# A change to a kernel

A Trainium2 kernel in raw Bass. Each change is traced through the code before it is run; then its result is given, and at the end why.

## The kernel

This version passes the check below. Parts that the changes do not touch are left out, as marked.

~~~python
import concourse.bass as bass
from concourse import mybir
from contextlib import ExitStack
class Steps:
    def __init__(self, sem, names):
        self.sem, self.names = sem, names.split()
    def at(self, round_, name=None):
        n = len(self.names) if name is None else self.names.index(name) + 1
        return round_ * len(self.names) + n
def mixed_layer(nc, x, ctx_in, decay, bonus, gate_w, gate_b, ew1, eb1, ew2, eb2, sw1, sb1, sw2, sb2, out):
    f32, f32r, bf16 = mybir.dt.float32, mybir.dt.float32r, mybir.dt.bfloat16
    i32, u32 = mybir.dt.int32, mybir.dt.uint32
    ALU, ACT, AX = mybir.AluOpType, mybir.ActivationFunctionType, mybir.AxisListType
    P = 128
    B, T, D = x.shape
    E, _, HR = ew1.shape
    S_EXP, _, HS = sw1.shape
    GB = 4
    NQ = B // GB
    TT = 32
    TB = T // TT
    NT = NQ * TB
    QT = GB * T
    NTOK = B * T
    KC = D // P
    CB = D // 32
    CW = CB + KC
    CPS = HS // P
    CH = S_EXP * CPS
    NCH = NQ * CH
# ... lines 31 to 37 left out
    RING = 3
# ... lines 39 to 45 left out
    TH = T // 2
    TS = TH + 1
# ... lines 48 to 56 left out
    xn_dram = nc.dram_tensor("xn_rows", (NTOK, D), f32, kind="Internal").ap()
    table_dram = nc.dram_tensor("slot_table", (TROWS * P, 1), i32, kind="Internal").ap()
    y_dram = nc.dram_tensor("expert_rows", (SLOT_TILES * P, D), f32, kind="Internal").ap()
    keep_dram = nc.dram_tensor("rows_kept", (2, P, TB * D), f32, kind="Internal").ap()
# ... lines 61 to 63 left out
    top = ExitStack()
    with top:
        def sb(name, shape, dt=f32, where=top):
            return where.enter_context(nc.sbuf_tensor(name, shape, dt))
        def sem(name):
            return top.enter_context(nc.semaphore(name))
        token_mem = ExitStack()
        xs = sb("xs", [P, 2, 2, KC, QT], f32r, token_mem)
        xhi, xlo = xs[:, :, 0], xs[:, :, 1]
        X2 = sb("X2", [P, NQ, TB, D], where=token_mem)
        token_mem.close()
        early_mem = ExitStack()
        xf = sb("xf", [P, KC, HQ], where=early_mem)
        pw_a = sb("pw_a", [P, 3, 2, D], where=early_mem)
        sb("tokens_and_first_rows", [P, 2 * KC * QT + 2 * TB * D], where=early_mem)
        pw_b = sb("pw_b", [P, 4, 2, D], where=early_mem)
        early_mem.close()
        EH = E // 2
        last_tokens = 2 * KC * QT
        raw_mem = ExitStack()
        sb("tokens_kept_raw", [P, last_tokens], where=raw_mem)
        e2raw = sb("e2raw", [P, E, D], where=raw_mem)
        raw_mem.close()
        low_mem = ExitStack()
        sb("tokens_kept", [P, last_tokens], where=low_mem)
        e2lo = sb("e2lo", [P, E, D], f32r, low_mem)
        low_mem.close()
        sb("tokens_and_rows", [P, 2 * last_tokens + NQ * TB * D])
        first_mem = ExitStack()
        sb("early_rows", [P, RING, QT], where=first_mem)
        grow0 = sb("grow0", [P, KC, T], where=first_mem)
        boost0 = sb("boost0", [P, KC, T], where=first_mem)
        keep1 = sb("keep1", [P, CB, T1], where=first_mem)
        vp2 = sb("vp2", [P, 2, CB, TT], where=first_mem)
        sb("low_rows", [P, 2 * RING * QT - 2 * KC * T - CB * T1 - 2 * D], where=first_mem)
        pw_c = sb("pw_c", [P, 2, RING, D], where=first_mem)
        first_mem.close()
        ring_mem = ExitStack()
        hf = sb("hf", [P, RING, QT], where=ring_mem)
        hhi = sb("hhi", [P, RING, QT], f32r, ring_mem)
        hlo = sb("hlo", [P, RING, QT], f32r, ring_mem)
        w2hi = sb("w2hi", [P, RING, D], f32r, ring_mem)
        w2lo = sb("w2lo", [P, RING, D], f32r, ring_mem)
        w2_raw = sb("w2_raw", [P, RING, D], where=ring_mem)
        w1hi = sb("w1hi", [P, RING, KC, P], f32r, ring_mem)
        w1lo = sb("w1lo", [P, RING, KC, P], f32r, ring_mem)
        w1_raw = sb("w1_raw", [P, RING, KC, P], where=ring_mem)
        ring_mem.close()
        routed_mem = ExitStack()
        xgT = sb("xgT", [P, 2, KC, P], where=routed_mem)
        e1 = sb("e1", [P, 3, KC, P], where=routed_mem)
        xg_more = sb("xg_more", [P, 4, D], where=routed_mem)
        sb("shared_rows", [P, KC * P], where=routed_mem)
        rf = sb("rf", [P, RB, P], where=routed_mem)
        rhi = sb("rhi", [P, RB, P], f32r, routed_mem)
        ysb = sb("ysb", [P, YB, D], where=routed_mem)
        rlo = sb("rlo", [P, 2, P], f32r, routed_mem)
        routed_mem.close()
        sb("rings", [P, 9 * RING * D])
        ident = sb("ident", [P, P])
# ... lines 124 to 133 left out
        wu = sb("wu", [2 * CW, GB, 32])
        wuT = sb("wuT", [P, 2 * CW])
        w_neg = sb("w_neg", [P, CW])
        w_pos = sb("w_pos", [P, CW])
        w_down = sb("w_down", [P, CW])
        uw = sb("uw", [P, CW])
        cap_uw = sb("cap_uw", [P, CW])
        cap = sb("cap", [P, 1])
        shift = sb("shift", [P, 1])
        carry = sb("carry", [P, 2])
# ... lines 144 to 153 stand in the diff
        st6 = sb("st6", [P, TB, 6])
        mv = sb("mv", [P, TB, 2])
        veps = sb("veps", [P, TB])
        rstd = sb("rstd", [P, TB])
        logits = sb("logits", [P, TB, E])
        gates = sb("gates", [P, TB, E])
        gmax = sb("gmax", [P, TB])
        gsum = sb("gsum", [P, TB])
        grec = sb("grec", [P, TB])
        gt = sb("gt", [P, E])
# ... lines 164 to 187 left out
        zero_mem = ExitStack()
        zero_i = sb("zero_i", [P, (TROWS * P) // P], i32, zero_mem)
        zero_mem.close()
        bias_s = sb("bias_s", [P, D])
        wkv_mem = ExitStack()
        kn = sb("kn", [P, TB, D], where=wkv_mem)
        vin = sb("vin", [P, TB, D], where=wkv_mem)
        grow = sb("grow", [P, CB, T], where=wkv_mem)
        boost = sb("boost", [P, CB, T], where=wkv_mem)
        keep = sb("keep", [P, CB, TS], where=wkv_mem)
        ek = sb("ek", [P, CB, TH], where=wkv_mem)
        vp = sb("vp", [P, CB, TH], where=wkv_mem)
        es = sb("es", [P, CB, TS], where=wkv_mem)
        ev = sb("ev", [P, CB, TS], where=wkv_mem)
        qq = sb("qq", [P, CB, TS], where=wkv_mem)
        pp = sb("pp", [P, CB, TS], where=wkv_mem)
        den = sb("den", [P, CB, TH], where=wkv_mem)
        num = sb("num", [P, CB, TH], where=wkv_mem)
# ... lines 206 to 211 stand in the diff
        weights_mem.close()
        yg = sb("yg", [P, NQ, 2, TB, D])
        rvT = sb("rvT", [1, P], i32)
        NS = SLOT_TILES + 8
        xrow = sb("xrow", [P, NS], i32)
        bslot = sb("bslot", [P, NS])
        slot_mem = ExitStack()
        cmp = sb("cmp", [P, E, TPE], where=slot_mem)
        rv = sb("rv", [P, P], where=slot_mem)
        ohT = sb("ohT", [64, P], where=slot_mem)
# ... lines 222 to 225 left out
        slot_mem.close()
        xg = sb("xg", [P, 4, D])
# ... lines 228 to 230 left out
        acc = [top.enter_context(nc.psum_tensor(f"acc{i}", [P, D], f32)) for i in range(TB)]
        up = [top.enter_context(nc.psum_tensor(f"up{i}", [P, QT], f32)) for i in range(RING)]
        misc = top.enter_context(nc.psum_tensor("misc", [P, 512], f32))
        RANK0 = 256
        t_bank = [misc, up[0]]
# ... lines 236 to 239 left out
        def part(buf, i):
            return flat(buf[:])[:, D * (i % 2):D * (i % 2) + D].rearrange("p (c t) -> p c t", t=TT)
        def state(buf):
            return flat(buf[:])[:, 0:CB * T1].rearrange("p (c t) -> p c t", t=T1)
# ... lines 244 to 260 left out
        x_bank = [misc, misc, acc[2], misc]
# ... lines 262 to 281 left out
        gexp, xhi_ok, bias_in, bias_ok, s_in, bst = sem("gexp"), sem("xhi_ok"), sem("bias_in"), sem("bias_ok"), sem("s_in"), sem("bst")
        uw_ps = sem("uw_ps")
        xT_ps, gate_ps, lg_ps, rank_ps = sem("xT_ps"), sem("gate_ps"), sem("lg_ps"), sem("rank_ps")
        b1_ps, cnt_ps, rv_ps, ids_ps, bs_ps = sem("b1_ps"), sem("cnt_ps"), sem("rv_ps"), sem("ids_ps"), sem("bs_ps")
        b1_ok = sem("b1_ok")
        ln1 = Steps(sem("ln1"), "s0 s1 s2 s3 a0 a1 a2 a3 veps n0 n1 n2 n3")
        early1 = Steps(sem("early1"), "s a veps")
        kn_ok = sem("kn_ok")
        early2 = Steps(sem("early2"), "s a veps")
        tab = Steps(sem("tab"), "wu neg pos down uw cap")
        boost_arg = sem("boost_arg")
        tabs0 = Steps(sem("tabs0"), "keep grow boost")
        rec0 = Steps(sem("rec0"), "ln rec")
        tabs = Steps(sem("tabs"), "grow relu boost keep")
        wt = Steps(sem("wt"), "tk tv")
        wkv0 = Steps(sem("wkv0"), "es cq sq h hv den ev cp sp num nt nr y")
        wkv = Steps(sem("wkv"), "es h ev hv cq sq den cp sp num nt nr y ty")
# ... lines 299 to 304 stand in the diff
        pcon = Steps(sem("pcon"), "ramp id0 tri0 id tri ie eb thr ip tok stage z")
        cph = Steps(sem("cph"), "cnt cmp nt tend fin etile move es ctiles ts trow0 rve eq trow oh tri mul shift row")
        tvec = Steps(sem("tvec"), "rvT ohT idf xrow bs")
        pst, cz = sem("pst"), sem("cz")
        rT, rup, ry = sem("rT"), sem("rup"), sem("ry")
        r2hi, r2lo = sem("r2hi"), sem("r2lo")
        r1, rxc, rhh, rff, rhl, rye = sem("r1"), sem("rxc"), sem("rhh"), sem("rff"), sem("rhl"), sem("rye")
        yst = [sem(f"yst{i}") for i in range(YB)]
        comb1, comb2s = sem("comb1"), sem("comb2s")
        block = top.enter_context(nc.Block())
# ... lines 315 to 319 left out
        def chunk_of(c):
            i = c % CH
# ... lines 322 to 334 left out
        def tokens(c):
            return slice(HQ, QT) if late_half(c) else slice(0, QT)
        def last_schedule(step, head, tile, late, final, extra):
            c0 = CH * (NQ - 1)
# ... lines 339 to 354 left out
        e2_order = [e for k in range(CH) for e in e2_at(k)]
        def schedule(q, step, head, half, mid, tile, late=None, final=None, extra=lambda k: None):
            eng = step.engine
            c0 = CH * q
# ... lines 359 to 386 left out
            assert at == c0 + CH
# ... lines 388 to 399 left out
        def _(sp):
# ... lines 401 to 422 left out
            def load_tiles(tiles):
                rows = slice(tiles[0], tiles[-1] + 1)
                for g in range(GB):
                    sp.dma_start(X2[32 * g:32 * g + 32, 0, rows], xq[0, g, :, rows]).then_inc(x_tile[tiles[0]], 16)
            def load_values(tiles):
                rows = slice(tiles[0], tiles[-1] + 1)
                for g in range(GB):
                    sp.dma_start(vin[32 * g:32 * g + 32, rows], vq[0, g, :, rows]).then_inc(v_tile[tiles[0]], 16)
            def load_pre(p):
                sp.dma_start(early_w1(p).rearrange("p (k h) -> p k h", k=KC),
# ... lines 433 to 438 left out
            sp.dma_start(gw_f[:], gate_w.rearrange("(k p) e -> p k e", p=P)).then_inc(c_in, 16)
            sp.dma_start(gb_b[:], gate_b.rearrange("(o e) -> o e", o=1).broadcast_to([P, E])).then_inc(c_in, 16)
            sp.dma_start(b1_rows[:], sb1.rearrange("s (n h) -> (s n) h", h=P)).then_inc(c_in, 16)
# ... lines 442 to 445 left out
            for e, row in ((0, bias_s[:]), (1, bias_g[:, 0])):
                sp.dma_start(row, sb2[e:e + 1].broadcast_to([P, D])).then_inc(s_in, 16)
# ... lines 448 to 451 left out
            for c in range(CH):
# ... lines 453 to 455 left out
                if c == CH // 4:
                    load_rows(2)
                if c == CH - 6:
                    load_ctx(2)
            for q in range(1, NQ):
                last = q == NQ - 1
                c0 = CH * q
                chunks = HOLD - c0 if last else CH
# ... lines 464 to 466 left out
                if last:
# ... lines 468 to 470 left out
                    sp.wait_ge(gate_ps, NQ - 1)
# ... lines 472 to 474 left out
                rounds = 1 + E // 4 if last else (chunks - 3) // 3
# ... lines 476 to 480 left out
                if last:
# ... lines 482 to 496 left out
                for n in range(3 * rounds, chunks):
                    load_w2(c0 + n, c0 + n, n)
                    load_w1(c0 + n + 3, c0 + n + 3, (n + 3) % CH)
            for c in (HOLD, HOLD + 1):
                load_w2(c, c, c % CH)
# ... lines 502 to 504 left out
            for c in range(HOLD, NCH):
                if c >= HOLD + 2:
                    load_w2(c, c, c % CH)
                if c + 3 < NCH:
                    load_w1(c + 3, c + 3, (c + 3) % CH)
# ... lines 510 to 525 left out
        def _(pe):
# ... lines 527 to 530 left out
            def up_product(c, static, q):
# ... lines 532 to 537 left out
                for k in range(KC):
                    last = splits(up[slot][:, tok], (w1hi[:, slot, k], w1lo[:, slot, k]),
                                  (xhi[:, par, k, tok], xlo[:, par, k, tok]), k == 0, k == KC - 1)
                last.then_inc(up_done, 1)
# ... lines 542 to 544 left out
            def routed_T(s):
# ... lines 546 to 548 left out
                for k in range(KC):
                    last = nc.tensor.transpose(t_bank[i][:, P * k:P * k + P], gathered(s)[:, P * k:P * k + P],
                                               ident[:])
                last.then_inc(rT, 1)
# ... lines 553 to 558 left out
            class step:
                engine = pe
                def __new__(cls, c, static=None):
                    static = c if static is None else static
                    q, n = static // CH, static % CH
                    slot = static % RING
                    ahead = static + 2
                    new_block = isinstance(c, int) and ahead % CH == 0 and ahead < NCH
                    more = not isinstance(c, int) or ahead < HOLD or c >= HOLD and ahead < NCH
                    if more and not new_block:
                        up_product(c + 2, ahead, ahead // CH)
# ... lines 570 to 585 left out
                    ends = isinstance(c, int) and n == CH - 1
                    for t in tiles:
                        last = nc.tensor.matmul(acc[t][:], hlo[:, slot, P * t:P * t + P], w2hi[:, slot],
                                                start=False,
                                                stop=ends or isinstance(c, int) and c == HOLD - 1
                                                and acc[t] in y_bank)
                    last.then_inc(down_done, 1)
                    if new_block:
                        block_ready(ahead // CH)
                        up_product(c + 2, ahead, ahead // CH)
            def transpose_x(t, rows, bank):
                pe.wait_ge(norm, t + 1)
                for k in range(KC):
# ... lines 599 to 604 stand in the diff
                    nc.tensor.matmul(misc[:], gw2[:, k], xhi[:, (q + 1) % 2, k], start=k == 0, stop=False)
                    last = nc.tensor.matmul(misc[:], gw2[:, k], xlo[:, (q + 1) % 2, k], start=False, stop=k == KC - 1)
# ... lines 607 to 615 stand in the diff
                nc.tensor.matmul(misc[:, RANK0:RANK0 + E], tri[:], member[:], start=True, stop=False)
                nc.tensor.matmul(misc[:, RANK0:RANK0 + E], ones_bf[:], msum[:], start=False, stop=True)\
                    .then_inc(rank_ps, 1)
            pe.wait_ge(pcon.sem, pcon.at(0, "id"))
            def key_T(i):
                pe.wait_ge(kn_ok, i + 1)
                if i == 2:
                    pe.wait_ge(x2_ok, 1)
                if i == 3:
                    pe.wait_ge(v_ok, TB)
                for k in range(KC):
                    last = nc.tensor.transpose(key_bank[i][:, P * k:P * k + P], kn[:, i, P * k:P * k + P], ident[:])
                last.then_inc(kT_ps, 1)
            def value_T(i):
                pe.wait_ge(v_tile[min(i, 2)], 16 * GB)
                for k in range(KC):
                    last = nc.tensor.transpose(value_bank[i][:, P * k:P * k + P], vin[:, i, P * k:P * k + P], ident[:])
                last.then_inc(vT_ps, 1)
            def result_T(i):
# ... lines 635 to 639 left out
                rows = flat(den[:])[:, D * (i % 2):D * (i % 2) + D]
                for k in range(KC):
                    last = nc.tensor.transpose(result_bank[i][:, P * k:P * k + P], rows[:, P * k:P * k + P], ident[:])
                last.then_inc(yT_ps, 1)
            def early_x(i):
                if i == 0:
                    pe.wait_ge(b1_ok, 1)
# ... lines 647 to 652 left out
            nc.tensor.transpose(misc[:, 0:2 * CW], wu[:].rearrange("b g c -> b (g c)"),
                                ident[0:2 * CW, 0:2 * CW]).then_inc(uw_ps, 1)
# ... lines 655 to 662 left out
            nc.tensor.transpose(misc[:, 0:CH], b1_rows[:], ident[0:CH, 0:CH]).then_inc(b1_ps, 1)
            early_x(0)
            def pre_up_product(n):
# ... lines 666 to 670 left out
                for k in range(KC):
                    last = nc.tensor.matmul(up[n % RING][:, up_piece(n)], early_w1(p)[:, P * k:P * k + P], xf[:, k, P * i:P * i + P],
                                            start=k == 0, stop=k == KC - 1)
                last.then_inc(pre_up, 1)
# ... lines 675 to 700 left out
            for q in range(NQ):
                def head(j, q=q):
                    if j == 0:
                        gate_transpose(q)
                def tile(tb, j, q=q):
                    t = TB * q + tb
                    if j == 0 and q < NQ - 1:
                        pe.wait_ge(gsm.sem, gsm.at(q, "lg"))
                        if not isinstance(t, int) or t:
                            pe.wait_ge(rt.sem, rt.at(t - 1, "rank"))
                        transpose_x(t + TB, xt, misc)
                    if j == 1:
# ... lines 713 to 718 stand in the diff
                        routing_products(t)
                def late(j):
                    if j == 0:
                        pe.wait_ge(rt.sem, rt.at(NT - 1, "msum"))
                        nc.tensor.matmul(misc[:, 0:E], ones_bf[:], msum[:], start=True, stop=True)\
                            .then_inc(cnt_ps, 1)
                    if j == 2:
                        pe.wait_ge(cph.sem, cph.at(0))
                        nc.tensor.transpose(misc[:, 0:P], rv[:], ident[:]).then_inc(rv_ps, 1)
                def final(j):
                    if j == 0:
                        pe.wait_ge(tvec.sem, tvec.at(0, "idf"))
                        nc.tensor.transpose(misc[:, P:2 * P], ids_f[:], ident[:]).then_inc(ids_ps, 1)
                        nc.tensor.matmul(misc[:, 2 * P:3 * P], eb1_at[32:32 + E], ohT[32:32 + E], start=True,
# ... lines 733 to 737 left out
            def routed_up(s):
# ... lines 739 to 741 left out
                for k in range(KC):
                    last = nc.tensor.matmul(r_bank[s % 2][:, 0:P], e1[:, s % 3, k], xgT[:, s % 2, k],
                                            start=k == 0, stop=k == KC - 1)
                last.then_inc(rup, 1)
# ... lines 746 to 777 left out
            for t in range(TB):
                for c in (NCH - 2, NCH - 1):
# ... lines 780 to 782 left out
                    last = nc.tensor.matmul(acc[t][:], hlo[:, slot, tok], w2hi[:, slot], start=False,
                                            stop=c == NCH - 1)
                last.then_inc(tile_ready, 1)
        @block.scalar
        def _(act):
            def split_w1(c, static):
# ... lines 789 to 791 left out
                nc.scalar.copy(w1hi[:, slot], w1_raw[:, slot]).then_inc(w1_hi, 1)
            def split_w2(c, static):
                slot = static % RING
                act.wait_ge(w2_in[slot], 16 * uses(c, static))
                nc.scalar.copy(w2hi[:, slot], w2_raw[:, slot]).then_inc(w2_hi, 1)
            class step:
                engine = act
                def __new__(cls, c, static=None):
                    static = c if static is None else static
                    slot, n = static % RING, static % CH
                    cc = chunk_of(c) if isinstance(c, int) else c - CH * (static // CH)
                    bias, tok = b1_col[:, bass.ds(cc, 1)], tokens(c)
                    last = isinstance(c, int) and c == NCH - 1
                    if last:
                        act.wait_ge(down_done, c - 2)
                        split_w2(c, static)
                    act.wait_ge(b1_ok, 1)
                    act.wait_ge(up_done, c + 1)
                    need(act, down_done, c - 2)
                    nc.scalar.activation(hhi[:, slot, tok], up[slot][:, tok], ACT.Gelu, bias=bias).then_inc(h_hi, 1)
                    act.wait_ge(b1_ok, 1)
                    need(act, h_lo, c - 2)
                    nc.scalar.activation(hf[:, slot, tok], up[slot][:, tok], ACT.Gelu, bias=bias).then_inc(h_full, 1)
                    if not last:
# ... lines 816 to 818 left out
            def wkv_exp(r):
                act.wait_ge(wt.sem, wt.at(r - HT, "tk"))
                act.wait_ge(con.sem, con.at(0, "shift"))
                nc.scalar.activation(ek[:], ek[:], ACT.Exp, bias=shift[:]).then_inc(wexp.sem, 1)
# ... lines 823 to 829 left out
            def early_exp(i):
# ... lines 831 to 834 left out
                nc.scalar.activation(part(ek, i), key_bank[i][:].rearrange("p (c t) -> p c t", t=TT), ACT.Exp,
                                     bias=shift[:]).then_inc(ek_ok, 1)
            def early_values(i):
                act.wait_ge(vT_ps, i + 1)
                nc.scalar.copy(values(i), value_bank[i][:].rearrange("p (c t) -> p c t", t=TT)).then_inc(v_ok, 1)
# ... lines 840 to 844 left out
            def first_keep():
                act.wait_ge(tab.sem, tab.at(0, "neg"))
                nc.scalar.activation(keep1[:, :, 1:].rearrange("p (c g) t -> p c g t", g=GB),
                                     w_neg[:, CB:].unsqueeze(2).unsqueeze(3).broadcast_to([P, KC, GB, TT]), ACT.Exp)\
                    .then_inc(tabs0.sem, 1)
            def first_grow():
                act.wait_ge(tab.sem, tab.at(0, "down"))
                act.wait_ge(pcon.sem, pcon.at(0, "ramp"))
                for b in range(KC):
                    last = nc.scalar.activation(grow0[:, b], ramp[:], ACT.Exp, scale=w_down[:, CB + b:CB + b + 1])
                last.then_inc(tabs0.sem, 1)
# ... lines 856 to 859 left out
            def table_grow(b):
                ins = nc.scalar.activation(grow[:, b], ramp[:], ACT.Exp, scale=w_down[:, b:b + 1])
                if b == CB - 1:
                    ins.then_inc(tabs.sem, 1)
            def table_relu(b):
# ... lines 865 to 867 left out
                ins = nc.scalar.activation(boost[:, b, 1:], ramp[:, 1:], ACT.Relu, bias=cap_uw[:, b:b + 1],
                                           scale=w_pos[:, b:b + 1])
                if b == CB - 1:
                    ins.then_inc(tabs.sem, 1)
            def table_boost():
                act.wait_ge(tabs.sem, tabs.at(0, "relu"))
                nc.scalar.activation(boost[:], boost[:], ACT.Exp, bias=cap[:], scale=-1.0).then_inc(tabs.sem, 1)
            def table_keep():
                nc.scalar.activation(keep[:, :, 1:], w_neg[:, 0:CB].unsqueeze(2).broadcast_to([P, CB, TH]), ACT.Exp)\
                    .then_inc(tabs.sem, 1)
            def gate_exp(q):
                act.wait_ge(gsm.sem, gsm.at(q, "sub"))
                nc.scalar.activation(gates[:], gates[:], ACT.Exp).then_inc(gexp, 1)
            def x_hi(t, par, tb, bank):
                act.wait_ge(xT_ps, t + 1)
                nc.scalar.copy(xhi[:, par, :, bass.ds(P * tb, P)],
                               bank[:].rearrange("p (k n) -> p k n", k=KC)).then_inc(xhi_ok, 1)
            def split_e2(e):
                part = 0 if e < EH else 1 + (e - EH) // 2
                act.wait_ge(e2_in[part], 16 * (2 if part else EH))
                nc.scalar.copy(e2hi[:, e], e2raw[:, e]).then_inc(r2hi, 1)
            nc.scalar.preload_act_table_set("natural_log_exp_and_others")
            for at, vector in ((0, decay), (CW, bonus)):
                act.dma_start(wu[at + CB:at + CW], vector.rearrange("(b g p) -> b g p", g=GB, p=32)).then_inc(uw_in, 16)
                act.dma_start(wu[at:at + CB], vector.rearrange("(b o p) -> b o p", o=1, p=32)
                              .broadcast_to([CB, GB, 32])).then_inc(uw_in, 16)
# ... lines 894 to 896 left out
            def x_full(i):
                act.wait_ge(xT_ps, i + 1)
                nc.scalar.copy(xf[:, :, P * i:P * i + P],
                               x_bank[i][:].rearrange("p (k n) -> p k n", k=KC)).then_inc(xf_ok, 1)
            def x_hi_again(i):
                act.wait_ge(xf_ok, i + 1)
                tok = slice(P * i, P * i + P)
                nc.scalar.copy(xhi[:, 1, :, tok], xf[:, :, tok]).then_inc(xhi_ok, 1)
            def pre_gelu(n):
                p = n % PRE
                act.wait_ge(b1_ok, 1)
                act.wait_ge(pre_up, n + 1 + RING if n < RING else n + 1)
                need(act, pre_down, n - 5)
                nc.scalar.activation(hf[:, n % RING, piece(n)], up[n % RING][:, up_piece(n)], ACT.Gelu,
                                     bias=b1_col[:, p:p + 1]).then_inc(pre_h, 1)
# ... lines 912 to 917 left out
            for b in range(CB // 2 - 1):
                table_grow(b)
            early_reciprocal(0)
            for b in range(CB // 2 - 1, CB):
# ... lines 922 to 926 left out
            nc.scalar.copy(b1_col[:], misc[:, 0:CH]).then_inc(b1_ok, 1)
# ... lines 928 to 969 left out
            for q in range(NQ):
# ... lines 971 to 976 left out
                        nc.scalar.preload_act_table_set("natural_log_exp_and_others")
                        wkv_exp(r)
                        if r == 2:
                            table_keep()
                    if j == 6:
                        nc.scalar.preload_act_table_set("natural_log_exp_and_others")
                        wkv_reciprocal(r)
                def tile(tb, j, q=q):
                    if j == 1 and q < NQ - 1:
# ... lines 986 to 991 stand in the diff
                schedule(q, step, head, half, lambda: None, tile, lambda j: None, extra=extra)
            act.wait_ge(tvec.sem, tvec.at(0))
            act.wait_ge(down_done, HOLD - 2)
            def routed_h(s):
                i, bank = s % RB, r_bank[s % 2]
                b = bslot[:, s:s + 1]
                act.wait_ge(rup, s + 1)
                need(act, ry, s - RB + 1)
                nc.scalar.activation(rhi[:, i], bank[:, 0:P], ACT.Gelu, bias=b).then_inc(rhh, 1)
                need(act, rhl, s - RB + 1)
                nc.scalar.activation(rf[:, i], bank[:, 0:P], ACT.Gelu, bias=b).then_inc(rff, 1)
            def routed_y(s):
# ... lines 1004 to 1006 left out
                nc.scalar.copy(ysb[:, n], y_bank[s % 2][:]).then_inc(rye, 1)
# ... lines 1008 to 1024 left out
        def _(dve):
# ... lines 1026 to 1033 left out
            class step:
                engine = dve
                def __new__(cls, c, static=None):
                    static = c if static is None else static
                    slot = static % RING
                    last = isinstance(c, int) and c == NCH - 1
                    if last:
# ... lines 1041 to 1048 left out
                    if not last:
# ... lines 1050 to 1060 left out
            def after(steps, r, name):
                dve.wait_ge(steps.sem, steps.at(r, name))
            def ln1_stats(q):
# ... lines 1064 to 1071 left out
                V.tensor_scalar(veps[:], mv[:, :, 1], EPS, None, ALU.add).then_inc(ln1.sem, 1)
# ... lines 1073 to 1082 left out
            def early_moments(steps, i):
# ... lines 1084 to 1086 left out
                V.tensor_scalar(veps[:, i:i + 1], mv[:, i, 1:2], EPS, None, ALU.add).then_inc(steps.sem, 1)
# ... lines 1088 to 1112 left out
            def early_times(table, i):
                return table[:, :, TT * i:TT * i + TT].unsqueeze(2).broadcast_to([P, KC, GB, TT])
# ... lines 1115 to 1134 left out
            def early_scan(i):
# ... lines 1136 to 1143 left out
                edo(V.tensor_tensor_scan(flat(state(qq)), flat(keep1[:]), flat(state(es)), 0.0, ALU.mult, ALU.add))
            def early_den(i):
                after(wkv0, i, "hv")
                edo(V.scalar_tensor_tensor(out=part(den, i), in0=part(den, i), scalar=TOP,
                                           in1=state(qq)[:, :, 0:TT], op0=ALU.min, op1=ALU.add))
            def early_ev(i):
                edo(V.tensor_tensor(state(ev)[:, :, 1:], state(es)[:, :, 1:], values(i), ALU.mult))
            def early_num(i):
# ... lines 1152 to 1156 left out
                edo(V.tensor_tensor_scan(flat(state(pp)), flat(keep1[:]), flat(state(ev)), 0.0, ALU.mult, ALU.add))
                after(wkv0, i, "sp")
                edo(V.tensor_tensor(part(num, i), state(pp)[:, :, 0:TT], part(num, i), ALU.add))
            def early_result(i):
# ... lines 1161 to 1163 left out
                edo(V.scalar_tensor_tensor(out=part(yy, i), in0=part(den, i), scalar=-2.0, in1=part(yy, i),
                                           op0=ALU.add, op1=ALU.mult))
# ... lines 1166 to 1168 left out
            def early_add(i):
                dve.wait_ge(yT_ps, i + 1)
                V.tensor_tensor(X2[:, 0, i], X2[:, 0, i], result_bank[i][:], ALU.add).then_inc(x2_ok, 1)
# ... lines 1172 to 1174 left out
            def wkv_key_rows(q, s):
                r, rows = 2 * q + s - 2, bass.ds(TB // 2 * s, TB // 2)
# ... lines 1177 to 1181 left out
                V.transpose(ek[:].rearrange("p c (tb t) -> p c tb t", t=TT),
                            kn[:, rows, :].rearrange("p tb (c k) -> p c tb k", k=32)).then_inc(wt.sem, 1)
            def wkv_value_rows(q, s):
                r, rows = 2 * q + s - 2, bass.ds(TB // 2 * s, TB // 2)
# ... lines 1186 to 1190 left out
                V.transpose(vp[:].rearrange("p c (tb t) -> p c tb t", t=TT),
                            vin[:, rows, :].rearrange("p tb (c k) -> p c tb k", k=32)).then_inc(wt.sem, 1)
            def wkv_part(q, s, part):
                r = 2 * q + s - 2
                times = bass.ds(TH * s, TH)
# ... lines 1196 to 1218 left out
                elif part == 4:
                    after(tabs, 0, "keep")
                    do(V.tensor_scalar(es[:, :, 0:1], qq[:, :, TH:], carry[:, bass.ds(s, 1)], None, ALU.mult))
                    after(wkv, r, "cq")
                    do(V.tensor_tensor_scan(flat(qq[:]), flat(keep[:]), flat(es[:]), 0.0, ALU.mult, ALU.add))
                elif part == 5:
                    after(wkv, r, "sq")
                    do(V.scalar_tensor_tensor(out=den[:], in0=den[:], scalar=TOP, in1=qq[:, :, 0:TH], op0=ALU.min,
                                              op1=ALU.add))
                    do(V.tensor_scalar(ev[:, :, 0:1], pp[:, :, TH:], carry[:, bass.ds(s, 1)], None, ALU.mult))
                elif part == 6:
                    after(wkv, r, "cp")
                    do(V.tensor_tensor_scan(flat(pp[:]), flat(keep[:]), flat(ev[:]), 0.0, ALU.mult, ALU.add))
                    after(wkv, r, "sp")
                    do(V.tensor_tensor(num[:], pp[:, :, 0:TH], num[:], ALU.add))
                elif part == 7:
# ... lines 1235 to 1237 left out
                    do(V.scalar_tensor_tensor(out=yy[:], in0=den[:], scalar=-2.0, in1=yy[:],
                                              op0=ALU.add, op1=ALU.mult))
# ... lines 1240 to 1244 left out
            def wkv_back(q, s):
                r, rows = 2 * q + s - 2, bass.ds(TB // 2 * s, TB // 2)
# ... lines 1247 to 1250 left out
                V.tensor_tensor(X2[:, q, rows, :], X2[:, q, rows, :], yT, ALU.add).then_inc(x2_ok, 1)
            def tdo(ins):
                ins.then_inc(tab.sem, 1)
            def tables():
                dve.wait_ge(uw_ps, 1)
                tdo(V.tensor_copy(wuT[:], misc[:, 0:2 * CW]))
# ... lines 1257 to 1261 left out
                tdo(V.tensor_tensor(uw[:], wuT[:, CW:], w_pos[:], ALU.add))
                after(tab, 0, "uw")
                tdo(V.tensor_scalar(cap_uw[:], uw[:], -1.0, CAP, ALU.mult, ALU.add))
            def ln2_quad(q):
# ... lines 1266 to 1273 left out
                V.tensor_scalar(veps[:], mv[:, :, 1], EPS, None, ALU.add).then_inc(ln2.sem, 1)
            def ln2_apply(q, tb, t, rows):
                dve.wait_ge(rstd2, TB + q)
                dve.wait_ge(xn_out, 16 * t)
                dve.wait_ge(xT_ps, t)
                V.tensor_scalar(rows, X2[:, q, tb], mv[:, tb, 0:1],
                                rstd[:, bass.ds(tb, 1)], ALU.subtract, ALU.mult).then_inc(norm, 1)
            def x_lo(tb, par, t, bank):
                dve.wait_ge(xhi_ok, t + 1)
                tok = bass.ds(P * tb, P)
                V.tensor_tensor(xlo[:, par, :, tok], bank[:].rearrange("p (k n) -> p k n", k=KC),
                                f(xhi[:, par, :, tok]), ALU.subtract).then_inc(xlo_ok, 1)
            def spread(col):
                return col.unsqueeze(2).broadcast_to([P, TB, E])
# ... lines 1288 to 1301 stand in the diff
                V.tensor_tensor(gates[:], logits[:], spread(gmax[:]), ALU.subtract).then_inc(gsm.sem, 1)
            def gates_norm(q):
                dve.wait_ge(gexp, q + 1)
                V.tensor_reduce(gsum[:], gates[:], AX.X, ALU.add).then_inc(gsm.sem, 1)
                after(gsm, q, "sum")
                V.reciprocal(grec[:], gsum[:]).then_inc(gsm.sem, 1)
                after(gsm, q, "rec")
                V.tensor_tensor(gates[:], gates[:], spread(grec[:]), ALU.mult).then_inc(gsm.sem, 1)
            def rdo(ins):
                ins.then_inc(rt.sem, 1)
            def route_pick(q, tb, t):
                after(gsm, q, "gates")
# ... lines 1314 to 1331 left out
                rdo(V.tensor_tensor(member[:], oh[:, 0], oh[:, 1], ALU.add))
            def route_place(t):
                dve.wait_ge(rank_ps, t + 1)
                rdo(V.tensor_tensor(rb[:], misc[:, RANK0:RANK0 + E], ebase[:], ALU.add))
# ... lines 1336 to 1339 left out
                rdo(V.tensor_reduce(posf[:], rsel[:], AX.X, ALU.add))
# ... lines 1341 to 1344 left out
                rdo(V.tensor_tensor(msum[:], msum[:], member[:], ALU.add))
            def route_bias(q, t):
                rows = X2[:].rearrange("p q t d -> p (q t) d")[:, t]
# ... lines 1348 to 1350 left out
                for j in range(2):
                    if j:
                        dve.wait_ge(bias_ok, 3 * t + 1)
                    V.scalar_tensor_tensor(out=rows, in0=bias_g[:, j], scalar=gate[:, bass.ds(2 * t + j, 1)], in1=rows,
                                           op0=ALU.mult, op1=ALU.add).then_inc(bias_ok, 1)
                after(con, 0, "shb")
                dve.wait_ge(bias_ok, 3 * t + 2)
                V.tensor_tensor(rows, rows, bias_s[:], ALU.add).then_inc(bias_ok, 1)
# ... lines 1359 to 1361 left out
            def take_block(q):
                dve.wait_ge(down_done, CH * (q + 1))
                dve.wait_ge(bias_ok, 3 * (TB * (q + 1) - 1))
                for t in range(TB):
                    V.tensor_tensor(X2[:, q, t], X2[:, q, t], acc[t][:], ALU.add).then_inc(acc_free, 1)
# ... lines 1367 to 1380 left out
            const(V.memset(flat(qq[:])[:, CB * T1:], 0.0))
            const(V.memset(flat(pp[:])[:, CB * T1:], 0.0))
            def gate_weights():
# ... lines 1384 to 1386 left out
                const(V.tensor_copy(gw2[:, :, 0:E], gw_f[:]))
                after(con, 0, "ghi")
                const(V.tensor_tensor(gw2[:, :, 32:32 + E], gw_f[:], f(gw2[:, :, 0:E]), ALU.subtract))
            def shared_bias():
                dve.wait_ge(s_in, 16 * S_EXP)
                const(V.tensor_tensor(bias_s[:], bias_s[:], bias_g[:, 0], ALU.add))
# ... lines 1393 to 1456 left out
            for q in range(NQ):
# ... lines 1458 to 1472 left out
                    ln2_quad(q + 1)
                def half(s, j, q=q):
                    wkv_part(q + 1, s, j)
                def tile(tb, j, q=q):
                    t = TB * q + tb
                    if j == 0:
                        if q < NQ - 1:
                            ln2_apply(q + 1, tb, t + TB, xt)
                        route_pick(q, tb, t)
                    if j == 1:
                        if q < NQ - 1:
                            if q:
                                dve.wait_ge(up_done, CH * q)
                            x_lo(tb, q % 2, t + TB, misc)
                        if not isinstance(t, int) or t:
                            route_bias(q, t - 1)
                    if j == 2:
                        route_place(t)
                    if isinstance(tb, int) and tb == TB - 1 and q + 2 < NQ:
                        if j == 2:
                            ln1_stats(q + 2)
                def late(j):
                    if j == 1:
                        slots()
                    if j == 2:
# ... lines 1498 to 1500 left out
                def slots():
                    dve.wait_ge(cnt_ps, 1)
                    dve.wait_ge(cz, 2)
                    cdo(V.tensor_copy(cnt[:], misc[:, 0:E]))
                    after(cph, 0, "cnt")
                    cdo(V.tensor_tensor(cmp[:], cnt[:].unsqueeze(2).broadcast_to([P, E, TPE]),
                                        thr[:].unsqueeze(1).broadcast_to([P, E, TPE]), ALU.is_gt))
                    after(cph, 0, "cmp")
                    cdo(V.tensor_reduce(nt[:], cmp[:], AX.X, ALU.add))
                    after(cph, 0, "nt")
                    cdo(V.tensor_tensor_scan(tend[:], ones16[:], nt[:], 0.0, ALU.mult, ALU.add))
# ... lines 1512 to 1517 left out
                    cdo(V.tensor_reduce(e_s[:], fin_e[:], AX.X, ALU.add))
                    cdo(V.tensor_tensor(fin_n[:], fin_e[:], nt[:], ALU.mult))
                    after(cph, 0, "ctiles")
                    cdo(V.tensor_reduce(ts[:], fin_n[:], AX.X, ALU.add))
                    cdo(V.scalar_tensor_tensor(out=trow[:], in0=e_s[:], scalar=float(TPE), in1=iota_p[:],
                                               op0=ALU.mult, op1=ALU.add))
                    cdo(V.tensor_scalar(rv[:, 0:1], e_s[:], float(E - 1), None, ALU.min))
                    after(rt, NT - 1, None)
                    cdo(V.tensor_tensor(pick[:], e_all[:].rearrange("p n j -> p (n j)").unsqueeze(2)
                                        .broadcast_to([P, NT * 2, E]),
                                        iota_e[:].unsqueeze(1).broadcast_to([P, NT * 2, E]), ALU.is_equal))
# ... lines 1529 to 1533 left out
                    cdo(V.tensor_tensor(pick[:], pick[:], move[:].unsqueeze(1).broadcast_to([P, NT * 2, E]),
                                        ALU.mult))
                    after(cph, 0, "mul")
                    cdo(V.tensor_reduce(moved[:], pick[:], AX.X, ALU.add))
                    after(cph, 0, "shift")
                    cdo(V.tensor_tensor(row_all[:], pos_all[:], moved[:].rearrange("p (n j) -> p n j", j=2),
                                        ALU.add))
                def final(j):
                    if j == 0:
                        dve.wait_ge(rv_ps, 1)
                        V.tensor_copy(rvT[:], misc[0:1, 0:P]).then_inc(tvec.sem, 1)
                        V.tensor_copy(ohT[32:32 + E], misc[32:32 + E, 0:P]).then_inc(tvec.sem, 1)
                        dve.wait_ge(tab_in, 16)
                        V.tensor_copy(ids_f[0:SLOT_TILES], ids_i[0:SLOT_TILES]).then_inc(tvec.sem, 1)
                    if j == 1:
                        dve.wait_ge(ids_ps, 1)
                        dve.wait_ge(bs_ps, 1)
                        V.tensor_copy(xrow[:], misc[:, P:P + NS]).then_inc(tvec.sem, 1)
                        V.tensor_copy(bslot[:], misc[:, 2 * P:2 * P + NS]).then_inc(tvec.sem, 1)
# ... lines 1553 to 1561 left out
            def routed_x(s):
                dve.wait_ge(rT, s + 1)
                need(dve, rup, s - 1)
                V.tensor_copy(xgT[:, s % 2], t_bank[s % 2][:].rearrange("p (k n) -> p k n", k=KC)).then_inc(rxc, 1)
# ... lines 1566 to 1575 left out
            for t in range(len(y_bank)):
                V.tensor_tensor(X2[:, NQ - 1, t], X2[:, NQ - 1, t], y_bank[t][:], ALU.add).then_inc(acc_free, 1)
# ... lines 1578 to 1584 left out
            def take_rows(k):
# ... lines 1586 to 1590 left out
                for tb in range(TB):
# ... lines 1592 to 1594 left out
                    V.scalar_tensor_tensor(out=X2[:, q, tb], in0=yg[:, q, j, tb], scalar=c_all[:, t, j:j + 1],
                                           in1=X2[:, q, tb], op0=ALU.mult, op1=ALU.add)\
# ... lines 1597 to 1606 left out
            for t in range(TB):
                dve.wait_ge(tile_ready, t + 1)
                V.tensor_tensor(X2[:, NQ - 1, t], X2[:, NQ - 1, t], acc[t][:], ALU.add).then_inc(acc_free, 1)
        @block.gpsimd
        def _(pool):
            G = nc.gpsimd
            def const(ins):
                ins.then_inc(pcon.sem, 1)
            const(G.iota(ramp[:], [[1, T]], base=0, channel_multiplier=0, allow_small_or_imprecise_dtypes=True))
            const(G.memset(ident[:], 0.0))
            const(G.memset(tri[:], 1.0))
            pool.wait_ge(pcon.sem, pcon.at(0, "tri0"))
            const(G.affine_select(out=ident[:], in_=ident[:], compare_op=ALU.not_equal, fill=1.0, base=0,
# ... lines 1620 to 1641 left out
            def store_rows(t, rows):
                pool.wait_ge(norm, t + 1)
                pool.dma_start(xn_tiles[t], rows).then_inc(xn_out, 16)
            def scatter(t):
                need(pool, scat, 32 * t)
                G.tensor_copy(tok_stage[:], tokid[:, bass.ds(t, 1)]).then_inc(pst, 1)
# ... lines 1648 to 1650 left out
                pool.indirect_dma_start(out=table_dram[:, :], out_offset=bass.IndirectOffsetOnAxis(
                    ap=pos_stage[:, 0:1], axis=0), in_=tok_stage[:], in_offset=None).then_inc(scat, 16)
                pool.indirect_dma_start(out=table_dram[:, :], out_offset=bass.IndirectOffsetOnAxis(
                    ap=pos_stage[:, 1:2], axis=0), in_=tok_stage[:], in_offset=None).then_inc(scat, 16)
            def gather_bias(t):
# ... lines 1656 to 1661 left out
                G.tensor_copy(bias_stage[:], at[:, bass.ds(2 * t, 2)]).then_inc(bst, 1)
                pool.wait_ge(bst, t + 1)
                apart(pool)
                for j in range(2):
                    pool.indirect_dma_start(out=bias_g[:, j], out_offset=None, in_=eb2[:, :],
                                            in_offset=bass.IndirectOffsetOnAxis(ap=bias_stage[:, j:j + 1], axis=0))\
# ... lines 1668 to 1672 left out
            def boost_args():
# ... lines 1674 to 1676 left out
                for b in range(KC):
                    last = G.tensor_scalar(boost0[:, b, 1:], ramp[:, 1:], w_down[:, CB + b:CB + b + 1],
                                           uw[:, CB + b:CB + b + 1], ALU.mult, ALU.add)
                last.then_inc(boost_arg, 1)
# ... lines 1681 to 1688 left out
            for i in range(TB):
                store_rows(i, xn[:, i])
                if i + 1 < TB:
                    rstd_tile(early2, i + 1, rstd2)
            pool.wait_ge(tz, 16)
            for q in range(NQ):
                def head(j, q=q):
                    if q < NQ - 1:
                        if j == 0:
                            rstd_quad(q + 1)
                    elif j == 0:
                        pool.wait_ge(xT_ps, NT)
                        pool.wait_ge(xn_out, 16 * NT)
                        G.memset(rv[:], 0.0).then_inc(cz, 1)
                        G.memset(ids_f[:], 0.0).then_inc(cz, 1)
                def mid(q=q):
                    rstd_quad2(q + 1)
                def tile(tb, j, q=q):
                    if j == 0 and q < NQ - 1:
                        store_rows(TB * (q + 1) + tb, xt)
                    if j == 1:
                        gather_bias(TB * q + tb)
                    if j == 2:
                        scatter(TB * q + tb)
                def late(j):
                    if j == 2:
                        pool.wait_ge(cph.sem, cph.at(0))
                        pool.wait_ge(scat, 32 * NT)
                        pool.indirect_dma_start(out=ids_i[0:SLOT_TILES, :], out_offset=None, in_=table_rows[:, :],
                                                in_offset=bass.IndirectOffsetOnAxis(
# ... lines 1719 to 1721 left out
            def gather(s):
                need(pool, rT, s - XGB + 1)
                pool.indirect_dma_start(out=gathered(s), out_offset=None, in_=xn_dram[:, :],
                                        in_offset=bass.IndirectOffsetOnAxis(ap=xrow[:, s:s + 1], axis=0))\
# ... lines 1726 to 1748 left out
            def gather_rows(k):
# ... lines 1750 to 1752 left out
                for tb in range(TB):
                    pool.indirect_dma_start(out=yg[:, q, j, tb], out_offset=None, in_=y_dram[:, :],
                                            in_offset=bass.IndirectOffsetOnAxis(
# ... lines 1756 to 1778 left out
~~~

## The check

Each version is built for the chip and then run in the instruction-level simulator with its race detector on. The run must end, and the outputs must be finite and agree with the reference within bounds. A version can fail by a data race, a semaphore race, a deadlock, NaN or inf, wrong values, a read of memory that it has not written, or a refusal by the build. The simulator fills memory that was never written with NaN and refuses most reads of bytes that still belong to an earlier tile. The race detector takes semaphore waits and drains, with what follows from them, as order. Queue order serves between TensorE's matmuls and transposes, except in the row-tile case below; on another engine it does not order a compute instruction's write after an earlier compute instruction's read, whatever the distance. It also counts as data races, when nothing orders them, two engines on one PSUM bank and 32-partition quadrant, reads included; two matmuls from different row tiles of one tiling mode into one bank and quadrant; and two Pool instructions in which different Q7 cores both read or both write the same 16 partitions, the cores being counted from each operand's start partition. A wait on an engine's compute instruction covers its earlier compute instructions. Most reads of SBUF or PSUM bytes last written under another tensor's name are refused, padding included.

## Change 1, to the kernel above

~~~diff
--- before.py
+++ after.py
@@ -144,10 +144,13 @@
         gw_f = sb("gw_f", [P, KC, E])
         gw2 = sb("gw2", [P, KC, P], f32r)
         gb_b = sb("gb_b", [P, E])
-        b1_rows = sb("b1_rows", [CH, P])
+        b1_mem = ExitStack()
+        b1_rows = sb("b1_rows", [CH, P], where=b1_mem)
+        b1_mem.close()
+        gw4 = sb("gw4", [P, KC, 32])
         b1_col = sb("b1_col", [P, CH])
         eb1_at = sb("eb1_at", [64, P])
-        lgT = sb("lgT", [64, D])
+        lgT = sb("lgT", [P, D])
         bias_g = sb("bias_g", [P, 2, D])
         bias_at = sb("bias_at", [P, NT, 2], i32)
         bias_stage = sb("bias_stage", [P, 2], i32)
@@ -206,6 +209,10 @@
         yy = sb("yy", [P, CB, TH], where=wkv_mem)
         ramp = sb("ramp", [P, T], where=wkv_mem)
         wkv_mem.close()
+        copy_mem = ExitStack()
+        sb("rows_to_den", [P, 6 * TB * D // 2 + 2 * CB * T + 5 * CB * TS], where=copy_mem)
+        xq4 = sb("xq4", [P, KC, QT], where=copy_mem)
+        copy_mem.close()
         weights_mem = ExitStack()
         ew1_sb = sb("ew1_sb", [P, E, KC, P], where=weights_mem)
         e2hi = sb("e2hi", [P, E, D], f32r, weights_mem)
@@ -299,6 +306,7 @@
         wexp = Steps(sem("wexp"), "e ln rec")
         ln2 = Steps(sem("ln2"), "s0 s1 s2 s3 a0 a1 a2 a3 veps")
         norm, xlo_ok, x2_ok = sem("norm"), sem("xlo_ok"), sem("x2_ok")
+        gw4_ok, xq_ok = sem("gw4_ok"), sem("xq_ok")
         gsm = Steps(sem("gsm"), "parts high lg max sub sum rec gates")
         rt = Steps(sem("rt"), "gt max idx idxf c e bi o1 o2 mem rank m1 m2 pos pint pall msum")
         con = Steps(sem("con"), "keep0 keep1 first0 boost0 cap shift c0 c1 half ms ones o16 gz qz pz ghi glo shb")
@@ -599,6 +607,13 @@
                     last = nc.tensor.transpose(bank[:, P * k:P * k + P], rows[:, P * k:P * k + P], ident[:])
                 last.then_inc(xT_ps, 1)
             def gate_product(q):
+                if q:
+                    pe.wait_ge(gw4_ok, 2)
+                    pe.wait_ge(xq_ok, TB * q)
+                    for k in range(KC):
+                        last = nc.tensor.matmul(misc[32 * k:32 * k + 32], gw4[:, k], xq4[:, k], start=True, stop=True)
+                    last.then_inc(gate_ps, 1)
+                    return
                 pe.wait_ge(con.sem, con.at(0, "glo"))
                 block_ready(q)
                 for k in range(KC):
@@ -607,9 +622,10 @@
                 last.then_inc(gate_ps, 1)
             def gate_transpose(q):
                 pe.wait_ge(gsm.sem, gsm.at(q, "parts"))
+                rows = P if q else 64
                 for tb in range(TB):
-                    last = nc.tensor.transpose(misc[:, 64 * tb:64 * tb + 64], lgT[:, P * tb:P * tb + P],
-                                               ident[0:64, 0:64])
+                    last = nc.tensor.transpose(misc[:, rows * tb:rows * tb + rows], lgT[0:rows, P * tb:P * tb + P],
+                                               ident[0:rows, 0:rows])
                 last.then_inc(lg_ps, 1)
             def routing_products(t):
                 pe.wait_ge(rt.sem, rt.at(t, "mem"))
@@ -713,6 +729,7 @@
                         if q < NQ - 1:
                             pe.wait_ge(xhi_ok, t + TB + 1)
                             pe.wait_ge(xlo_ok, t + TB + 1)
+                            pe.wait_ge(xq_ok, t + 1)
                         else:
                             pe.wait_ge(gsm.sem, gsm.at(q, "lg"))
                             pe.wait_ge(rt.sem, rt.at(t - 1, "msum"))
@@ -986,6 +1003,8 @@
                         if q:
                             act.wait_ge(up_done, CH * q)
                         x_hi(TB * (q + 1) + tb, q % 2, tb, misc)
+                        nc.scalar.copy(xq4[:, :, bass.ds(P * tb, P)],
+                                       misc[:].rearrange("p (k n) -> p k n", k=KC)).then_inc(xq_ok, 1)
                 def extra(k):
                     for e in e2_at(k):
                         split_e2(e)
@@ -1288,14 +1307,27 @@
             def gate_parts(q):
                 dve.wait_ge(gate_ps, q + 1)
                 after(con, 0, None)
-                V.tensor_copy(lgT[:], misc[0:64]).then_inc(gsm.sem, 1)
+                if q:
+                    V.tensor_copy(lgT[:], misc[:]).then_inc(gsm.sem, 1)
+                    return
+                V.tensor_copy(lgT[0:64], misc[0:64]).then_inc(gsm.sem, 1)
+                dve.wait_ge(b1_ok, 1)
+                V.memset(gw4[:], 0.0).then_inc(gw4_ok, 1)
+                dve.wait_ge(gw4_ok, 1)
+                V.tensor_copy(gw4[:, :, 0:E], gw_f[:]).then_inc(gw4_ok, 1)
             def gates_max(q):
                 dve.wait_ge(lg_ps, q + 1)
-                both = misc[:, 0:64 * TB].rearrange("p (t e) -> p t e", e=64)
-                V.tensor_tensor(logits[:], both[:, :, 0:E],
-                                gb_b[:].unsqueeze(1).broadcast_to([P, TB, E]), ALU.add).then_inc(gsm.sem, 1)
-                after(gsm, q, "high")
-                V.tensor_tensor(logits[:], logits[:], both[:, :, 32:32 + E], ALU.add).then_inc(gsm.sem, 1)
+                bias = gb_b[:].unsqueeze(1).broadcast_to([P, TB, E])
+                if q:
+                    parts = misc[:].rearrange("p (t g e) -> p t e g", g=KC, e=32)
+                    V.tensor_reduce(logits[:], parts[:, :, 0:E], AX.X, ALU.add).then_inc(gsm.sem, 1)
+                    after(gsm, q, "high")
+                    V.tensor_tensor(logits[:], logits[:], bias, ALU.add).then_inc(gsm.sem, 1)
+                else:
+                    both = misc[:, 0:64 * TB].rearrange("p (t e) -> p t e", e=64)
+                    V.tensor_tensor(logits[:], both[:, :, 0:E], bias, ALU.add).then_inc(gsm.sem, 1)
+                    after(gsm, q, "high")
+                    V.tensor_tensor(logits[:], logits[:], both[:, :, 32:32 + E], ALU.add).then_inc(gsm.sem, 1)
                 after(gsm, q, "lg")
                 V.tensor_reduce(gmax[:], logits[:], AX.X, ALU.max).then_inc(gsm.sem, 1)
                 after(gsm, q, "max")
~~~

### Trace

1. The hunks, in order.
 - Buffers: `b1_rows` moves to a scope closed at once; `gw4` [P, KC, 32] takes its address; `lgT` grows from 64 to 128 partitions.
 - `copy_mem` overlays the WKV area with a filler and `xq4` [P, KC, QT].
 - New semaphores `gw4_ok`, `xq_ok`.
 - `gate_product(q>=1)`: four independent products into quadrants of `misc`; `gate_transpose` uses 128 rows for q>=1.
 - PE tile j==1 gains `pe.wait_ge(xq_ok, t + 1)`.
 - ScalarE tile j==1 gains a second copy out of `misc`, into `xq4`.
 - `gate_parts` copies all of `misc` for q>=1 and builds `gw4` at q=0; `gates_max` sums four groups for q>=1.

2. Sizes. `x_hi` views `misc` [P, 512] as KC groups of P, so KC=4 and D=512. The products of QT columns fill `misc[:]`, so QT=512, T=128, TB=4. Then CB=16, TH=64, TS=65.

3. Does `gw4` fit over `b1_rows`? Both hold 128 floats per partition, 512 bytes, so later addresses do not move. Readers of `b1_rows`: the PE transpose that increments `b1_ps`, whose result ScalarE copies to `b1_col` with `b1_ok`. The builder code has `dve.wait_ge(b1_ok, 1)` before `V.memset(gw4[:], 0.0)`. What ScalarE waits on before that copy is left out, but the copy consumes the transpose. The memset covers every `gw4` byte under its own name, `gw4_ok` 1 orders the partial copy behind it, and PE waits for 2.

4. Where does `xq4` land? Filler: 6*2048/2 = 6144, plus 2*2048 = 4096, plus 5*1040 = 5200, giving 15440 floats. In the WKV area, kn+vin+ek+vp = 4096+2048 = 6144, grow+boost = 4096, keep+es+ev+qq+pp = 5200. So `xq4` begins at `den` and its 2048 floats cover `den` and `num` exactly (1024 each). The area does not grow.

5. Could the `xq4` write for block q+1 hit live `den`/`num`? The rows go through `wkv_back`, `ln2_quad`, then `ln2_apply` with `norm`, on DVE after the WKV work. PE's transpose waits `norm`, and ScalarE waits `xT_ps`. A wait on an engine's compute instruction covers its earlier compute instructions, so DVE's uses are behind. ScalarE's own earlier uses feed DVE through `wexp`, and part 7, where DVE would consume them, is partly left out; the finished rows in X2 depend on it. No fault shows.

6. Could the next WKV pass overwrite `xq4` before PE reads it? `gate_parts(q)` waits `gate_ps` at q+1, so DVE work placed after it follows the product. PE's `gate_transpose(q)` is at head j==0 and needs those parts. The DVE head lines are left out; the printed ones show no inversion.

7. Do the last-block weights overlap it? `ew1_sb` plus `e2hi` take E*1024 floats from the same base. `e2raw` sits at 4096 floats in the token area, where xs ends at 8192 and X2 begins. E is not printed directly, so this is left open.

8. Counts. ScalarE adds one `xq_ok` per tile: in block 0, tile 0 gives 1 and PE waits t+1=1; tile 3 gives 4, and `gate_product(1)` waits TB*1=4. In block 1, tile 1 has t=5 and gives 6. The last wait, TB*(NQ-1), equals the total. No deadlock here.

9. Quadrant products: `misc[32 * k:32 * k + 32]`, contraction 128, M=32, outputs at 0/32/64/96. Those are column tiles of a single full row range. The Trainium skill's PSUM page says `start` clears bits over the bank for only the written 32-partition quadrants, so the four products do not disturb each other. Both operands are f32.

10. Gates: the transpose of [128, 128] per tb fills `misc[:, 128*tb:...]`, column 32g+e holding group g. `parts` "p t e g" cut to 0:E gives [P, 4, E, 4], and the reduction over X sums the four k groups. Step count stays at parts, high, lg. The values come out right.

11. Now the added ScalarE copy and its neighbours. The queue is `x_hi(...)`, which reads `misc` and ends `.then_inc(xhi_ok, 1)`, followed immediately by `nc.scalar.copy(xq4[...], misc[:]...)` with `xq_ok`. Who else uses `misc` then? DVE at j==1 calls `x_lo(tb, q % 2, t + TB, misc)`: it does `dve.wait_ge(xhi_ok, t + 1)` and then reads `bank[:]`, which is `misc`.

12. First trip, q=0, tb=0: `x_lo` gets t=4 and waits `xhi_ok` 5. `x_hi` for tile 4 provides 5. From that moment DVE may read `misc` while ScalarE begins its second read of `misc`. Is there a wait separating them? DVE's call site adds only `if q: dve.wait_ge(up_done, CH * q)`; `x_lo` is printed whole and has no `xq_ok`. In the other direction ScalarE waits for no `xlo_ok` between the copies. The `xq_ok` wait added at PE j==1 orders PE alone.

13. Does sharing reads matter? The Trainium skill's PSUM page states that ScalarE-read with VectorE-read on one bank and quadrant raises a collision, same bytes or not. Both accesses cover 128 partitions of `misc`, all four quadrants. The same pair recurs at tb=3 and in middle blocks; with q>0 `up_done` at CH*q is an older event and does not cover the copy.

14. Before the change the single ScalarE read was ordered ahead of `x_lo` by `xhi_ok`; the second read comes after that increment and so escapes it.

15. Weighing. Space, aliasing, counts and arithmetic hold on the printed lines. The unordered pair in step 12 exists on every schedule, from block 0's first tile, before any `gate_product` on the new path. The forecast is a race report: a PSUM bank conflict on `misc` between the `xq4` copy and `x_lo`.

Verdict before the run: it fails with a data race (chance of passing: 4 in 100).

### Result

The version failed with a data race.

~~~text
PsumBankConflict: PSUM bank conflict (core 0): DVE READ(misc) and the earlier Activation READ(misc) both use PSUM bank 7, partitions 0-31, and nothing orders them: the earlier instruction is Activation instruction #193 and engine DVE is only synchronized with Activation instructions through #192.
Prior Instruction I-7369 : ACT TensorCopy out=[dt.float32@xq4_set:[[2048, 128], [512, 4], [1, 128]]] in=[dt.float32@misc_set:[[512, 128], [1, 512]]]  update:S[xq_ok]++1
Current Instruction I-9757 : DVE TensorTensor wait:S[xhi_ok]>=5 out=[dt.float32r@xs_set+2048:[[8192, 128], [512, 4], [1, 128]]] in=[dt.float32@misc_set:[[512, 128], [1, 512]], dt.float32@xs_set:[[8192, 128], [512, 4], [1, 128]]] op=AluOpType.subtract  update:S[xlo_ok]++1
~~~

## Trying a fix

Step 12 found this fault. ScalarE instruction #193, the copy into `xq4`, ends with `xq_ok`; the DVE subtract in `x_lo` carries only `xhi_ok>=5`, which reaches #192. Both read `misc`, bank 7. DVE needs a wait on that copy's own count, `t + 1`.

~~~diff
--- before.py
+++ after.py
@@ -1516,4 +1516,5 @@
                             if q:
                                 dve.wait_ge(up_done, CH * q)
+                            dve.wait_ge(xq_ok, t + 1)
                             x_lo(tb, q % 2, t + TB, misc)
                         if not isinstance(t, int) or t:
~~~

The wait puts each `x_lo` in the loop behind both ScalarE reads of `misc`. Tile t has exactly t + 1 `xq_ok` increments, and the copy waits for nothing from `x_lo`, so no cycle arises; sizes stay. The remaining risk is a hidden fault: `gate_product` for q above 0 no longer calls `block_ready`, and the waits at its call site are left out. The printed `xlo_ok` wait at PE j==1 likely covers it, so a pass is favoured. Chance of passing: 77 in 100.

The patched version read memory that it had not written, or went out of bounds.

~~~text
RuntimeError: Attempt to read data for sbuf tensor xq4 (id: 126) accessed memory that's potentially conflicting with
  - rv (line 67, 
~~~

### A second try, on top of the first

The bank conflict is gone; a fault that it hid shows. The message, cut after `rv`, says that a read of `xq4` meets bytes of `rv`. `xq4` spans floats 15440 to 17488 of the area opened after `bias_s`. `weights_mem.close()` reopens that area for `yg`, NQ*4096 floats, then `rvT`, `xrow`, `bslot`, `cmp` and `rv`; with NQ likely 4, `yg` ends at 16384 and `rv` lies inside `xq4`. In the last head Pool waits for `xT_ps` NT and `xn_out`, then clears `rv`. Both can precede `gate_product(NQ - 1)`, now the last reader of these bytes; step 7 compared only the weights. `copy_mem` set this off. Pool needs `gate_ps` at NQ, one increment per product, before either memset. The other printed writes under `slot_mem` names follow `cnt_ps` or later.

~~~diff
--- before.py
+++ after.py
@@ -1733,4 +1733,5 @@
                         pool.wait_ge(xT_ps, NT)
                         pool.wait_ge(xn_out, 16 * NT)
+                        pool.wait_ge(gate_ps, NQ)
                         G.memset(rv[:], 0.0).then_inc(cz, 1)
                         G.memset(ids_f[:], 0.0).then_inc(cz, 1)
~~~

`gate_ps` reaches NQ only when the last product has read `xq4`, and that product itself waits for every `xq_ok`, so both the read and the ScalarE writes precede the memset. The product needs only Pool work queued earlier, and DVE asks for `cz` 2 later, so a deadlock is unlikely. A write to the overlay from a left-out line, or a missing wait before `gate_product` at its call site, could still fail. Chance of passing: 80 in 100.

The patched version passed the check.

The run confirms both waits together in the simulator; the patched version was not run on a chip. Each wait orders real accesses, so the patch cures both faults and keeps the whole change. It gives up the freedom of DVE to start `x_lo` before the `xq4` copy ends, and of Pool to clear `rv` and `ids_f` before the last product. NQ of 4 and the `block_ready` risk rested on left-out lines; the pass does not print either.

## Why change 1 failed

The first fault is decided by the check and by the Trainium skill's PSUM page: two engines on one bank and quadrant conflict, reads against reads included. Before the change, `xhi_ok` came from ScalarE's only read of `misc` for the tile, and so protected `x_lo`. On a chip, by the same page, reads that overlap this way raise the error and mostly return wrong data.

The second fault is decided by the check's rule on bytes last written under another tensor's name. Before the change nothing named `xq4` lived there, and Pool's waits for `xT_ps` and `xn_out` sufficed.

The trace in hindsight. The first cause was reached by the right route. Steps 11 and 12 decided it, and step 13 supplied the read-against-read rule. The forecast of a data race was borne out.

What the trace missed was the second fault. Step 7 compared `xq4` only with the weights, so step 15's statement that aliasing holds went further than what was checked: `yg` starts from the same base, and `rv` comes after it. The first try's run named `rv` as conflicting with `xq4`, which shows the overlap; the value of NQ is still not printed. Waits that cover the transposes cover neither ScalarE's last copy into `xq4` nor PE's last read of it. `gate_ps` at NQ covers both, since the last product itself waits for the copies.

Steps 5 and 6 rested partly on left-out lines. The patched version leaves `xq4` over `den` and `num` and adds no wait for them, and it passed, which supports those steps as far as the simulator reaches. It also keeps the `gw4` overlay, the quadrant products and the reduction of steps 3, 9 and 10.

To carry over. When a change adds a second read of a PSUM bank after the instruction whose semaphore released that bank to another engine, check that the new read and the other engine's access are ordered, one way or the other, wherever they share a 32-partition quadrant, even if both only read. When it lays a buffer over reused memory, compare it with every other tenant of those bytes, and check that each tenant's first write is ordered, directly or through other waits, after the last use by the tenant before it.
